# A change to a kernel

A Trainium2 kernel in raw Bass. Each change is traced through the code before it is run; then its result is given, and at the end why.

## The inputs

From the reference program:

~~~python
kernel_name = 'mk_recurrent_d1_jaxref_r8_d65e1a'
~~~

The reference program's inputs, by name, type and shape:

~~~text
L0_attn_x: float32 [4, 512, 128]
L0_attn_Wq: float32 [128, 4096]
L0_attn_Wk: float32 [128, 4096]
L0_attn_Wv: float32 [128, 4096]
L0_attn_Wo: float32 [4096, 128]
L0_attn_bo: float32 [128]
L0_ffn_wqkv: float32 [2, 128, 1536]
L0_ffn_q_scale: float32 [2, 64]
L0_ffn_k_scale: float32 [2, 64]
L0_ffn_wo: float32 [2, 512, 128]
L0_ffn_ln_g: float32 [2, 128]
L0_ffn_ln_b: float32 [2, 128]
L0_ffn_w1: float32 [2, 128, 682]
L0_ffn_b1: float32 [2, 682]
L0_ffn_w2: float32 [2, 341, 128]
L0_ffn_b2: float32 [2, 128]
~~~

## The kernel

This version passes the check below. Parts that the changes do not touch are left out, as marked.

~~~python
import concourse.bass as bass
from concourse import mybir
from contextlib import ExitStack
FP32 = mybir.dt.float32
I32 = mybir.dt.int32
ALU = mybir.AluOpType
ACT = mybir.ActivationFunctionType
AX_X = mybir.AxisListType.X
BATCH, SEQ, DIM = 4, 512, 128
TOKENS = BATCH * SEQ
P = 128
LH, LD = 64, 64
LSCALE = LD ** -0.5
LEPS = 1e-6
DEPTH, FH, FD, WIN = 2, 8, 64, 64
INNER = FH * FD
HID = int(DIM * 4 * 2 / 3)
QK_SCALE = 8.0
LN_EPS = 1e-5
NORM_FLOOR_SQ = 1e-24
MASKED = -1e30
RSQRT_GUESS = 0x5F3759DF + 1
CT = 64
CHUNKS = TOKENS // (2 * CT)
HALF = P // 2
QT = SEQ // P
UNITS = DEPTH * BATCH
HID_TILES = [(f * P, min(P, HID - f * P)) for f in range(-(-HID // P))]
LANES = 2
KEYS = WIN + P
def nth(i, per_turn, k=0):
    return i * per_turn + k + 1
def wait_alone(engine, semaphore, value):
    engine.wait_ge(semaphore, value)
    engine.nop(nofuse=True)
RSQRT_STEPS = 11
def rsqrt(nc, dve, y, x, work, stepped, before):
    steps = [lambda: nc.vector.tensor_scalar(work.bitcast(I32), x.bitcast(I32), 1, -1,
                                             ALU.logical_shift_right, ALU.bitwise_xor),
             lambda: nc.vector.tensor_scalar(y.bitcast(I32), work.bitcast(I32), RSQRT_GUESS, None, ALU.add)]
    for _ in range(3):
        steps += [lambda: nc.vector.scalar_tensor_tensor(out=work, in0=y, scalar=-0.5, in1=y,
                                                         op0=ALU.mult, op1=ALU.mult),
                  lambda: nc.vector.tensor_tensor(work, work, x, ALU.mult),
                  lambda: nc.vector.scalar_tensor_tensor(out=y, in0=work, scalar=1.5, in1=y,
                                                         op0=ALU.add, op1=ALU.mult)]
    for k, step in enumerate(steps):
        step().then_inc(stepped, 1)
        dve.wait_ge(stepped, before + k + 1)
def build(nc, x, wq, wk, wv, wo, bo, wqkv, q_scale, k_scale, fwo, ln_g, ln_b,
          w1, b1, w2, b2, rot, out):
    with ExitStack() as ctx:
        def sb(name, shape, dtype=FP32, scope=ctx):
            return scope.enter_context(nc.sbuf_tensor(name, shape, dtype))
        keep = {
# ... lines 56 to 60 left out
            "psum": ctx.enter_context(nc.psum_tensor("psum", [P, 8, 512], FP32)),
            "lin_w_in": ctx.enter_context(nc.semaphore("lin_w_in")),
# ... lines 63 to 69 left out
class GateWeights:
    W_DMAS = 2 + len(HID_TILES)
    VEC_DMAS = DEPTH * (2 + 3 + 2 * len(HID_TILES))
    VECS = 3 + 2 * len(HID_TILES)
    def __init__(self, nc, scope, wqkv, q_scale, k_scale, fwo, ln_g, ln_b, w1, b1, w2, b2, rot):
        def sb(name, shape):
            return scope.enter_context(nc.sbuf_tensor(name, shape, FP32))
        def sem(name):
            return scope.enter_context(nc.semaphore(name))
# ... lines 79 to 82 left out
        self.w2 = sb("w2_sb", [P, len(HID_TILES), DIM])
        self.qk_gain = sb("qk_gain", [P, DEPTH, 2, FD])
        self.vec = sb("vec_all", [P, DEPTH, self.VECS])
        self.rot = sb("rot_sb", [P, 2, 2, QT, FD])
        self.vec_zero = sem("vec_zero")
        self.tab_in, self.vec_in, self.wqkv_in, self.w_in = sem("tab_in"), sem("vec_in"), sem("wqkv_in"), sem("w_in")
    def load_layer(self, sp, layer, wait_for):
        wqkv, _, _, fwo, _, _, w1, _, w2, _, _ = self.dram
        wait_for("wqkv")
        sp.dma_start(self.wqkv[:, :], wqkv[layer]).then_inc(self.wqkv_in, 16)
        wait_for("fwo")
        sp.dma_start(self.fwo[:, :, :], fwo[layer].rearrange("(c p) n -> p c n", p=P)).then_inc(self.w_in, 16)
        wait_for("w1")
        sp.dma_start(self.w1[:, :], w1[layer]).then_inc(self.w_in, 16)
        wait_for("w2")
        for f, (f0, m) in enumerate(HID_TILES):
            sp.dma_start(self.w2[0:m, f, :], w2[layer][f0:f0 + m, :]).then_inc(self.w_in, 16)
    def load_first(self, sp):
        _, q_scale, k_scale, _, ln_g, ln_b, _, b1, _, b2, rot = self.dram
# ... lines 102 to 104 left out
        for layer in range(DEPTH):
# ... lines 106 to 108 left out
            for n, src in enumerate((ln_g, ln_b, b2)):
                sp.dma_start(self.vec[:, layer, n:n + 1], src[layer].unsqueeze(1)).then_inc(self.vec_in, 16)
            for part in range(2):
                for f, (f0, m) in enumerate(HID_TILES):
                    n = 3 + part * len(HID_TILES) + f
                    sp.dma_start(self.vec[0:m, layer, n:n + 1],
                                 b1[layer][part * HID + f0:part * HID + f0 + m].unsqueeze(1)).then_inc(self.vec_in, 16)
def normalise_input(nc, keep, x, weights):
    x_tok, xn_t, res, ident, psum = (keep[n] for n in ("x_tok", "xn_t", "res", "ident", "psum"))
    x_by_chunk = x.rearrange("b t d -> (b t) d").rearrange("(h c s) d -> h s c d", h=2, s=CT)
    with ExitStack() as ctx:
        def sb(name, shape):
            return ctx.enter_context(nc.sbuf_tensor(name, shape, FP32))
        def sem(name):
            return ctx.enter_context(nc.semaphore(name))
# ... lines 124 to 132 left out
        def per_token(row):
            return stat[:, row, :].unsqueeze(2).broadcast_to([P, CHUNKS, DIM])
        @block.sync
        def _(sp):
            for h in range(2):
                sp.dma_start(x_tok[h * HALF:(h + 1) * HALF, :, :], x_by_chunk[h]).then_inc(x_in, 16)
            weights.load_first(sp)
        @block.gpsimd
        def _(pool):
            nc.gpsimd.memset(weights.vec[:, :, :], 0.0).then_inc(weights.vec_zero, 1)
            nc.gpsimd.memset(ident[:, :], 0.0).then_inc(ident_zero, 1)
            pool.wait_ge(ident_zero, 1)
            nc.gpsimd.affine_select(out=ident[:, :], in_=ident[:, :], compare_op=ALU.not_equal, fill=1.0,
                                    base=0, pattern=[[-1, P]], channel_multiplier=1).then_inc(ident_ready, 1)
        @block.vector
        def _(dve):
            dve.wait_ge(x_in, 32)
            nc.vector.reduce_sum(stat[:, 0, :], x_tok[:, :, :], AX_X).then_inc(stat_step, 1)
            dve.wait_ge(stat_step, 1)
            nc.vector.tensor_scalar(stat[:, 1, :], stat[:, 0, :], 1.0 / DIM, None, ALU.mult).then_inc(stat_step, 1)
            dve.wait_ge(stat_step, 2)
            nc.vector.tensor_tensor(xc[:, :, :], x_tok[:, :, :], per_token(1), ALU.subtract).then_inc(centred, 1)
            dve.wait_ge(squared, 1)
            nc.vector.reduce_sum(stat[:, 2, :], xsq[:, :, :], AX_X).then_inc(stat_step, 1)
            dve.wait_ge(stat_step, 3)
            nc.vector.tensor_scalar(stat[:, 3, :], stat[:, 2, :], 1.0 / DIM, LN_EPS, ALU.mult, ALU.add) \
                .then_inc(stat_step, 1)
            dve.wait_ge(stat_step, 4)
            rsqrt(nc, dve, stat[:, 0, :], stat[:, 3, :], stat[:, 1, :], rsqrt_step, 0)
            nc.vector.tensor_tensor(xc[:, :, :], xc[:, :, :], per_token(0), ALU.mult).then_inc(xn_ready, 1)
            dve.wait_ge(xn_t_ready, CHUNKS // 4)
            nc.vector.tensor_copy(xn_t[:, :], res[:, :, :].rearrange("p b t -> p (b t)"))
        @block.scalar
        def _(act):
            act.wait_ge(centred, 1)
            nc.scalar.activation(xsq[:, :, :], xc[:, :, :], ACT.Square).then_inc(squared, 1)
            flat = res[:, :, :].rearrange("p b t -> p (b t)")
            by_chunk = flat.rearrange("p (h c s) -> p c h s", h=2, s=CT)
            for g in range(CHUNKS // 4):
                act.wait_ge(turned, g + 1)
                src = psum[:, g, :].rearrange("p (c h s) -> p c h s", c=4, h=2)
                nc.scalar.activation(by_chunk[:, 4 * g:4 * g + 4], src, ACT.Copy).then_inc(xn_t_ready, 1)
        @block.tensor
        def _(pe):
            pe.wait_ge(ident_ready, 1)
            pe.wait_ge(xn_ready, 1)
            for c in range(CHUNKS):
                turn = nc.tensor.transpose(psum[:, c // 4, (c % 4) * P:(c % 4 + 1) * P], xc[:, c, :], ident[:, :])
                if c % 4 == 3:
                    turn.then_inc(turned, 1)
def gate_branch(nc, keep, weights, lin_w):
    res, gate, ident, psum = (keep[n] for n in ("res", "gate", "ident", "psum"))
    with ExitStack() as ctx:
        def sb(name, shape):
            return ctx.enter_context(nc.sbuf_tensor(name, shape, FP32))
        def sem(name):
            return ctx.enter_context(nc.semaphore(name))
        wqkv_sb, fwo_sb, w1_sb, w2_sb = weights.wqkv, weights.fwo, weights.w1, weights.w2
        qk_gain, vec_all, rot_sb = weights.qk_gain, weights.vec, weights.rot
        vec_in, tab_in, wqkv_in, w_in = weights.vec_in, weights.tab_in, weights.wqkv_in, weights.w_in
        vec_sb = sb("vec_sb", [P, weights.VECS])
        lng_sb, lnb_sb, b2_sb = (vec_sb[:, n:n + 1] for n in range(3))
        b1_sb = vec_sb[:, 3:].rearrange("p (a f) -> p a f", a=2)
        rot_gain = sb("rot_gain", [P, 2, 2, QT, FD])
        mean_w = sb("mean_w", [P, P])
        mask = sb("mask", [P, 2, KEYS])
        h_t = sb("h_t", [P, LANES, SEQ])
        v_tok = sb("v_tok", [P, LANES, QT, INNER])
        k_t = sb("k_t", [P, LANES, FH // 2, WIN + SEQ])
        o_t = [sb("o_t", [P, FH // 2, SEQ]), gate[:, :, :].rearrange("p (n c) d -> p n (c d)", n=FH // 2)]
        qk_work = sb("qk_work", [P, 5 * 2 * INNER])
        qk_sq, qk_raw, qk_cos, qk_sin, qk_rot = (
            qk_work[:, n * 2 * INNER:(n + 1) * 2 * INNER].rearrange("p (h d) -> p h d", d=FD) for n in range(5))
        q_t = sb("q_t", [P, FH, P])
        qk_stat = sb("qk_stat", [P, 4, 2 * FH])
        s_mask = sb("s_mask", [P, FH, KEYS])
        prob = sb("prob", [P, FH, 2 * P])
        s_stat = sb("s_stat", [P, 4, FH])
        ln_stat = sb("ln_stat", [P, 3, QT])
        p_both = sb("p_both", [P, 2, FH, P])
        p_own, p_prev = p_both[:, 0], p_both[:, 1]
        h2 = [h_t[:, l, :] for l in range(LANES)]
        spare = [qk_work, p_both[:, :, :, :].rearrange("p a h n -> p (a h n)")]
        hc, hsq = ([spare[l][:, n * SEQ:(n + 1) * SEQ] for l in range(LANES)] for n in range(2))
        diag = hsq
        ffn = [qk_work[:, 4 * SEQ:7 * SEQ].rearrange("p (f n) -> p f n", n=SEQ),
               s_mask[:, :, :].rearrange("p h k -> p (h k)").rearrange("p (f n) -> p f n", n=SEQ)]
        consts = sem("consts")
        gain_ready = sem("gain_ready")
        h_ready, qkv_ready = sem("h_ready"), sem("qkv_ready")
        sq_ready, v_ready, ss_ready, floor_ready = sem("sq_ready"), sem("v_ready"), sem("ss_ready"), sem("floor_ready")
        raw_ready, cos_ready, sin_ready, sum_ready, rot_ready = (
            sem("raw_ready"), sem("cos_ready"), sem("sin_ready"), sem("sum_ready"), sem("rot_ready"))
        qk_turned, qt_ready, kt_ready = sem("qk_turned"), sem("qt_ready"), sem("kt_ready")
        sim_ready, masked_ready, negmax_ready = sem("sim_ready"), sem("masked_ready"), sem("negmax_ready")
        exp_ready, rsum_ready, prob_ready = sem("exp_ready"), sem("rsum_ready"), sem("prob_ready")
        p_turned, p_kept, prev_kept = sem("p_turned"), sem("p_kept"), sem("prev_kept")
        pv_ready, ot_ready, wo_ready = sem("pv_ready"), sem("ot_ready"), sem("wo_ready")
        res_mid, h2_ready, mean_ready, hc_ready = sem("res_mid"), sem("h2_ready"), sem("mean_ready"), sem("hc_ready")
        hsq_ready, var_ready, rstd_ready, hn_ready = (sem("hsq_ready"), sem("var_ready"),
                                                      sem("rstd_ready"), sem("hn_ready"))
        hidden_ready, hln_ready, gelu_ready, ffn_ready = (sem("hidden_ready"), sem("hln_ready"),
                                                          sem("gelu_ready"), sem("ffn_ready"))
        rsqrt_step, ln_rsqrt_step, diag_ready = sem("rsqrt_step"), sem("ln_rsqrt_step"), sem("diag_ready")
        var_kept = sem("var_kept")
        w2_ready, unit_done = sem("w2_ready"), sem("unit_done")
        silu_ready, gate_turned, gate_ready = sem("silu_ready"), sem("gate_turned"), sem("gate_ready")
        block = ctx.enter_context(nc.Block())
        NF = len(HID_TILES)
        VEC_DMAS, W_DMAS = weights.VEC_DMAS, weights.W_DMAS
        PAIRS_OF_SEQ = BATCH // LANES
        SPLIT_F = 1
        TILES = LANES * QT
        STEPS = 2 * TILES
        HH = FH // 2
        LANE_BANK = [2, 7]
        G_BANK = [0, 3, 5]
        A_BANK = [1, 4, 6]
        def slot_bank(s):
            return 3 + 2 * (s % 2)
        TURN_BANK = slot_bank(0)
        def heads(s):
            return slice((s % 2) * HH, (s % 2 + 1) * HH)
        @block.sync
        def _(sp):
            for n, src in enumerate(lin_w):
                sp.dma_start(keep["lin_w"][:, n, :], src).then_inc(keep["lin_w_in"], 16)
            with sp.Fori(1, DEPTH) as layer:
                before = layer * PAIRS_OF_SEQ - 1
                last_use = {"wqkv": (qkv_ready, nth(before, TILES, TILES - 1)),
                            "fwo": (wo_ready, nth(before, LANES, LANES - 1)),
                            "w1": (hidden_ready, nth(before, LANES * NF, LANES * NF - 1)),
                            "w2": (w2_ready, nth(before, LANES, LANES - 1))}
                weights.load_layer(sp, layer, lambda name: sp.wait_ge(*last_use[name]))
        @block.gpsimd
        def _(pool):
            nc.gpsimd.memset(mean_w[:, :], 1.0 / DIM).then_inc(consts, 1)
            nc.gpsimd.memset(k_t[:, :, :, 0:WIN], 0.0).then_inc(consts, 1)
            nc.gpsimd.memset(prob[:, :, 0:WIN], 0.0).then_inc(consts, 1)
            nc.gpsimd.memset(mask[:, :, :], 0.0).then_inc(consts, 1)
            nc.gpsimd.memset(q_t[:, :, :], 0.0).then_inc(consts, 1)
            pool.wait_ge(consts, 5)
            nc.gpsimd.affine_select(out=mask[:, :, :], in_=mask[:, :, :], compare_op=ALU.is_ge, fill=MASKED,
                                    base=0, pattern=[[0, 2], [1, KEYS]], channel_multiplier=-1).then_inc(consts, 1)
            pool.wait_ge(consts, 6)
            nc.gpsimd.affine_select(out=mask[:, :, :], in_=mask[:, :, :], compare_op=ALU.is_ge, fill=MASKED,
                                    base=WIN, pattern=[[0, 2], [-1, KEYS]], channel_multiplier=1).then_inc(consts, 1)
            pool.wait_ge(consts, 7)
            nc.gpsimd.memset(mask[:, 0, 0:WIN], MASKED).then_inc(consts, 1)
            with pool.Fori(0, UNITS // LANES) as u:
                def rotate(g):
                    pool.wait_ge(raw_ready, nth(u, TILES, g))
                    if g:
                        pool.wait_ge(sum_ready, nth(u, TILES, g - 1))
                    for half in range(2):
                        to = slice(half * 32, half * 32 + 32)
                        of = slice(32 - half * 32, 64 - half * 32)
                        table = rot_gain[:, 1, :, g // LANES, to].unsqueeze(2).broadcast_to([P, 2, FH, 32])
                        part = nc.gpsimd.tensor_tensor(
                            qk_sin[:, :, to].rearrange("p (a h) d -> p a h d", a=2),
                            qk_raw[:, :, of].rearrange("p (a h) d -> p a h d", a=2), table, ALU.mult)
                    part.then_inc(sin_ready, 1)
                def add_parts(g):
                    pool.wait_ge(cos_ready, nth(u, TILES, g))
                    pool.wait_ge(sin_ready, nth(u, TILES, g))
                    nc.gpsimd.tensor_tensor(qk_cos, qk_cos, qk_sin, ALU.add).then_inc(sum_ready, 1)
                def scale(s):
                    pool.wait_ge(rsum_ready, nth(u, STEPS, s))
                    nc.gpsimd.tensor_tensor(prob[:, heads(s), WIN:], prob[:, heads(s), WIN:],
                                            s_stat[:, 3, heads(s)].unsqueeze(2).broadcast_to([P, HH, KEYS]),
                                            ALU.mult).then_inc(prob_ready, 1)
                rotate(0)
                add_parts(0)
                rotate(1)
                for g in range(TILES):
                    scale(2 * g)
                    if g + 1 < TILES:
                        add_parts(g + 1)
                    scale(2 * g + 1)
                    if g + 2 < TILES:
                        rotate(g + 2)
        @block.scalar
        def _(act):
            act.wait_ge(consts, 8)
            def square_and_values(u, g):
                act.wait_ge(qkv_ready, nth(u, TILES, g))
                if g:
                    act.wait_ge(cos_ready, nth(u, TILES, g - 1))
                    act.wait_ge(sin_ready, nth(u, TILES, g - 1))
                    act.wait_ge(ss_ready, nth(u, TILES, g - 1))
                qk = psum[:, 0:2, :].rearrange("p a n -> p (a n)")
                nc.scalar.activation(qk_raw.rearrange("p h d -> p (h d)"), qk, ACT.Copy).then_inc(raw_ready, 1)
                nc.scalar.activation(qk_sq.rearrange("p h d -> p (h d)"), qk, ACT.Square).then_inc(sq_ready, 1)
                nc.scalar.activation(v_tok[:, g % LANES, g // LANES, :], psum[:, 2, :], ACT.Copy).then_inc(v_ready, 1)
            def keep_turned_q(u, g):
                act.wait_ge(qk_turned, nth(u, TILES, g))
                for odd in range(2):
                    rows = slice(odd * HALF, (odd + 1) * HALF)
                    last = nc.scalar.activation(q_t[rows, odd::2, :],
                                                psum[rows, TURN_BANK, :].rearrange("p (h n) -> p h n", n=P), ACT.Copy)
                last.then_inc(qt_ready, 1)
            def exponentials(u, s):
                act.wait_ge(negmax_ready, nth(u, STEPS, s))
                for h in range(heads(s).start, heads(s).stop):
                    e = nc.scalar.activation(prob[:, h, WIN:], s_mask[:, h, :], ACT.Exp,
                                             bias=s_stat[:, 0, h:h + 1],
                                             accum_out=s_stat[:, 2, h:h + 1])
                e.then_inc(exp_ready, 1)
            def keep_turned_p(u, s):
                act.wait_ge(p_turned, nth(u, STEPS, s))
                own = nc.scalar.activation(p_own[:, heads(s), :].rearrange("p h n -> p (h n)"),
                                           psum[:, slot_bank(s), :], ACT.Copy)
                if s // 2 >= LANES and s % 2:
                    own = nc.scalar.activation(p_prev[:, heads(s), :].rearrange("p h n -> p (h n)"),
                                               psum[:, slot_bank(s) + 1, :], ACT.Copy)
                own.then_inc(p_kept, 1)
            def square_centred(u, l):
                act.wait_ge(hc_ready, nth(u, LANES, l))
                nc.scalar.activation(hsq[l], hc[l], ACT.Square).then_inc(hsq_ready, 1)
            def gain_and_bias(u, l):
                act.wait_ge(hn_ready, nth(u, LANES, l))
                nc.scalar.activation(h2[l], hc[l], ACT.Identity, bias=lnb_sb[:, 0:1],
                                     scale=lng_sb[:, 0:1]).then_inc(hln_ready, 1)
            def gelu(u, l, tiles=range(NF)):
                for f in tiles:
                    m = HID_TILES[f][1]
                    act.wait_ge(hidden_ready, nth(u, LANES * NF, l * NF + f))
                    nc.scalar.activation(ffn[l][0:m, f, :], psum[0:m, G_BANK[f], :], ACT.Gelu,
                                         bias=b1_sb[0:m, 1, f:f + 1]).then_inc(gelu_ready, 1)
            with act.Fori(0, DEPTH) as layer:
                with act.Fori(0, PAIRS_OF_SEQ) as b:
                    u = layer * PAIRS_OF_SEQ + b
                    square_and_values(u, 0)
# ... lines 366 to 382 left out
                    gelu(u, 1)
            act.wait_ge(unit_done, UNITS)
            by_chunk = res[:, :, :].rearrange("p b t -> p (b t)").rearrange("p (h c s) -> p c h s", h=2, s=CT)
            chunks = v_tok[:, 0].rearrange("p b t -> p (b t)").rearrange("p (c h s) -> p c h s", h=2, s=CT)
            nc.scalar.activation(chunks, by_chunk, ACT.Silu).then_inc(silu_ready, 1)
            for g in range(CHUNKS // 4):
                act.wait_ge(gate_turned, g + 1)
                nc.scalar.activation(gate[:, 4 * g:4 * g + 4, :].rearrange("p c n -> p (c n)"), psum[:, g, :],
                                     ACT.Copy).then_inc(gate_ready, 1)
        @block.vector
        def _(dve):
            dve.wait_ge(tab_in, 16)
            dve.wait_ge(vec_in, VEC_DMAS * 16)
            dve.wait_ge(consts, 8)
            def shift_into(dst, src):
                nc.vector.tensor_copy(dst[0:HALF, :], src[0:HALF])
                nc.vector.memset(dst[HALF:P, 0:1], 0.0)
                return nc.vector.tensor_copy(dst[HALF:P, 1:SEQ], src[HALF:P, 0:SEQ - 1])
            def sum_squares(u, g):
                dve.wait_ge(sq_ready, nth(u, TILES, g))
                nc.vector.reduce_sum(qk_stat[:, 0, :], qk_sq, AX_X).then_inc(ss_ready, 1)
            def inverse_norms(u, g):
                dve.wait_ge(ss_ready, nth(u, TILES, g))
                nc.vector.tensor_scalar(qk_stat[:, 2, :], qk_stat[:, 0, :], NORM_FLOOR_SQ, None, ALU.max) \
                    .then_inc(floor_ready, 1)
                dve.wait_ge(floor_ready, nth(u, TILES, g))
                rsqrt(nc, dve, qk_stat[:, 1, :], qk_stat[:, 2, :], qk_stat[:, 3, :], rsqrt_step,
                      (u * TILES + g) * RSQRT_STEPS)
            def cosine_part(u, g):
                dve.wait_ge(raw_ready, nth(u, TILES, g))
                table = rot_gain[:, 0, :, g // LANES, :].unsqueeze(2).broadcast_to([P, 2, FH, FD])
                nc.vector.tensor_tensor(qk_cos.rearrange("p (a h) d -> p a h d", a=2),
                                        qk_raw.rearrange("p (a h) d -> p a h d", a=2), table,
                                        ALU.mult).then_inc(cos_ready, 1)
            def normalise(u, g):
                dve.wait_ge(sum_ready, nth(u, TILES, g))
                nc.vector.tensor_tensor(qk_rot, qk_cos, qk_stat[:, 1, :].unsqueeze(2).broadcast_to([P, 2 * FH, FD]),
                                        ALU.mult).then_inc(rot_ready, 1)
            def mask_and_max(u, s):
                t = s // 2 // LANES
                dve.wait_ge(sim_ready, nth(u, STEPS, s))
                banks = psum[:, slot_bank(s):slot_bank(s) + 2, 0:2 * KEYS].rearrange("p a (h k) -> p a h k", k=KEYS)
                nc.vector.tensor_tensor(
                    s_mask[:, heads(s), :].rearrange("p (a h) k -> p a h k", h=2), banks,
                    mask[:, min(t, 1), :].unsqueeze(1).unsqueeze(1).broadcast_to([P, 2, 2, KEYS]),
                    ALU.add).then_inc(masked_ready, 1)
                dve.wait_ge(masked_ready, nth(u, STEPS, s))
                nc.vector.tensor_reduce(s_stat[:, 0, heads(s)], s_mask[:, heads(s), :], AX_X, ALU.max,
                                        negate=True).then_inc(negmax_ready, 1)
            def inverse_sums(u, s):
                dve.wait_ge(exp_ready, nth(u, STEPS, s))
                nc.vector.reciprocal(s_stat[:, 3, heads(s)], s_stat[:, 2, heads(s)]).then_inc(rsum_ready, 1)
            def keep_turned_k(u, g):
                lane, t = g % LANES, g // LANES
                dve.wait_ge(qk_turned, nth(u, TILES, g))
                nc.vector.tensor_copy(k_t[:, lane, :, WIN + t * P:WIN + (t + 1) * P],
                                      psum[:, TURN_BANK + 1, :].rearrange("p (h n) -> p h n", n=P)).then_inc(kt_ready, 1)
            def keep_prev(u, g):
                if g >= LANES:
                    s = 2 * g
                    dve.wait_ge(p_turned, nth(u, STEPS, s))
                    nc.vector.tensor_copy(p_prev[:, heads(s), :].rearrange("p h n -> p (h n)"),
                                          psum[:, slot_bank(s) + 1, :]).then_inc(prev_kept, 1)
            def keep_outputs(u, s):
                g = s // 2
                lane, t = g % LANES, g // LANES
                dve.wait_ge(pv_ready, nth(u, STEPS, s))
                pairs = slice((s % 2) * HH // 2, (s % 2 + 1) * HH // 2)
                nc.vector.tensor_copy(o_t[lane][:, pairs, t * P:(t + 1) * P],
                                      psum[:, 7, :].rearrange("p (h n) -> p h n", n=P)[:, pairs]).then_inc(ot_ready, 1)
            def add_attention(u, l, x):
                dve.wait_ge(wo_ready, nth(u, LANES, l))
                nc.vector.tensor_tensor(x, x, psum[:, LANE_BANK[l], :], ALU.add).then_inc(res_mid, 1)
                wait_alone(dve, res_mid, nth(u, LANES, l))
                shift_into(h2[l], x).then_inc(h2_ready, 1)
            def centre(u, l):
                dve.wait_ge(mean_ready, nth(u, LANES, l))
                nc.vector.tensor_tensor(hc[l], h2[l], psum[:, LANE_BANK[l], :], ALU.subtract).then_inc(hc_ready, 1)
            def inverse_deviation(u, l):
                dve.wait_ge(var_ready, nth(u, LANES, l))
                nc.vector.tensor_scalar(ln_stat[:, 0, :], psum[:, LANE_BANK[l], 0:QT], LN_EPS, None, ALU.add) \
                    .then_inc(var_kept, 1)
                dve.wait_ge(var_kept, nth(u, LANES, l))
                rsqrt(nc, dve, ln_stat[:, 1, :], ln_stat[:, 0, :], ln_stat[:, 2, :], ln_rsqrt_step,
                      (u * LANES + l) * RSQRT_STEPS)
                nc.vector.scalar_tensor_tensor(
                    out=diag[l].rearrange("p (t n) -> p t n", n=P),
                    in0=ln_stat[:, 1, :].unsqueeze(2).broadcast_to([P, QT, P]), scalar=float(DIM),
                    in1=ident[:, :].unsqueeze(1).broadcast_to([P, QT, P]), op0=ALU.mult, op1=ALU.mult) \
                    .then_inc(diag_ready, 1)
            def divide_by_deviation(u, l):
                dve.wait_ge(rstd_ready, nth(u, LANES, l))
                nc.vector.tensor_tensor(hc[l], hc[l], psum[:, LANE_BANK[l], :], ALU.mult).then_inc(hn_ready, 1)
            def apply_gate(u, l, tiles):
                for f in tiles:
                    m = HID_TILES[f][1]
                    dve.wait_ge(gelu_ready, nth(u, LANES * NF, l * NF + f))
                    nc.vector.scalar_tensor_tensor(out=ffn[l][0:m, f, :], in0=psum[0:m, A_BANK[f], :],
                                                   scalar=b1_sb[0:m, 0, f:f + 1], in1=ffn[l][0:m, f, :],
                                                   op0=ALU.add, op1=ALU.mult).then_inc(ffn_ready, 1)
            def add_feed_forward(u, l, x):
                dve.wait_ge(w2_ready, nth(u, LANES, l))
                nc.vector.scalar_tensor_tensor(out=x, in0=psum[:, LANE_BANK[l], :], scalar=b2_sb[:, 0:1],
                                               in1=x, op0=ALU.add, op1=ALU.add).then_inc(unit_done, 1)
            with dve.Fori(0, DEPTH) as layer:
                nc.vector.tensor_copy(vec_sb[:, :], vec_all[:, layer, :])
                for n in range(2):
                    gain = qk_gain[:, layer, n, :].unsqueeze(1)
                    nc.vector.tensor_tensor(rot_gain[:, 0, n], rot_sb[:, 0, n], gain.broadcast_to([P, QT, FD]), ALU.mult)
                    for half in range(2):
                        to = slice(half * 32, half * 32 + 32)
                        of = slice(32 - half * 32, 64 - half * 32)
                        last = nc.vector.tensor_tensor(rot_gain[:, 1, n, :, to], rot_sb[:, 1, n, :, to],
                                                       gain[:, :, of].broadcast_to([P, QT, 32]), ALU.mult)
                last.then_inc(gain_ready, 1)
                wait_alone(dve, gain_ready, layer + 1)
                with dve.Fori(0, PAIRS_OF_SEQ) as b:
                    u = layer * PAIRS_OF_SEQ + b
                    x = [res[:, b * LANES + l, :] for l in range(LANES)]
                    for l in range(LANES):
                        shift_into(h_t[:, l, :], x[l]).then_inc(h_ready, 1)
                    cosine_part(u, 0)
                    sum_squares(u, 0)
                    inverse_norms(u, 0)
                    normalise(u, 0)
                    keep_turned_k(u, 0)
                    for g in range(TILES):
                        mask_and_max(u, 2 * g)
                        if g:
                            keep_outputs(u, 2 * g - 1)
                        if g + 1 < TILES:
                            cosine_part(u, g + 1)
                        inverse_sums(u, 2 * g)
                        mask_and_max(u, 2 * g + 1)
                        if g + 1 < TILES:
                            sum_squares(u, g + 1)
                        keep_prev(u, g)
                        inverse_sums(u, 2 * g + 1)
                        if g + 1 < TILES:
                            inverse_norms(u, g + 1)
                            normalise(u, g + 1)
                        else:
                            add_attention(u, 0, x[0])
                        keep_outputs(u, 2 * g)
                        if g + 1 < TILES:
                            keep_turned_k(u, g + 1)
                    keep_outputs(u, STEPS - 1)
# ... lines 530 to 536 left out
                    divide_by_deviation(u, 1)
                    apply_gate(u, 0, range(SPLIT_F, NF))
                    apply_gate(u, 1, range(NF))
                    add_feed_forward(u, 0, x[0])
                    add_feed_forward(u, 1, x[1])
                    wait_alone(dve, unit_done, nth(u, LANES, LANES - 1))
        @block.tensor
        def _(pe):
            pe.wait_ge(consts, 8)
            def project(u, g):
                lane, t = g % LANES, g // LANES
                if g < LANES:
                    pe.wait_ge(h_ready, nth(u, LANES, lane))
                if g:
                    pe.wait_ge(sq_ready, nth(u, TILES, g - 1))
                    pe.wait_ge(v_ready, nth(u, TILES, g - 1))
                for n in range(3):
                    last = nc.tensor.matmul(psum[:, n, :], h_t[:, lane, t * P:(t + 1) * P],
                                            wqkv_sb[:, n * INNER:(n + 1) * INNER], start=True, stop=True)
                last.then_inc(qkv_ready, 1)
            def turn_qk(u, g):
                pe.wait_ge(rot_ready, nth(u, TILES, g))
                for n in range(2):
                    for pair in range(FH // 2):
                        pairs = qk_rot[:, n * FH + 2 * pair:n * FH + 2 * pair + 2, :]
                        last = nc.tensor.transpose(psum[:, TURN_BANK + n, pair * P:(pair + 1) * P],
                                                   pairs.rearrange("p h d -> p (h d)"), ident[:, :])
                last.then_inc(qk_turned, 1)
            def turned_p_kept(u, s):
                pe.wait_ge(p_kept, nth(u, STEPS, s))
                if s // 2 >= LANES and s % 2 == 0:
                    pe.wait_ge(prev_kept, nth(u, TILES - LANES, s // 2 - LANES))
# ... lines 569 to 581 left out
            def turn_probabilities(u, s):
                pe.wait_ge(prob_ready, nth(u, STEPS, s))
                for n in range(HH):
                    h = (s % 2) * HH + n
                    last = nc.tensor.transpose(psum[:, slot_bank(s), n * P:(n + 1) * P], prob[:, h, P:2 * P], ident[:, :])
                    if s // 2 >= LANES:
                        last = nc.tensor.transpose(psum[:, slot_bank(s) + 1, n * P:(n + 1) * P], prob[:, h, 0:P],
                                                   ident[:, :])
                last.then_inc(p_turned, 1)
            def times_values(u, s):
# ... lines 592 to 596 left out
                for n in range(HH):
                    h = (s % 2) * HH + n
                    o = psum[(h % 2) * HALF:(h % 2 + 1) * HALF, 7, (h // 2) * P:(h // 2 + 1) * P]
                    last = nc.tensor.matmul(o, v_tok[:, lane, t, h * FD:(h + 1) * FD], p_own[:, h, :],
                                            start=True, stop=(t == 0))
                    if t:
                        last = nc.tensor.matmul(o, v_tok[:, lane, t - 1, h * FD:(h + 1) * FD], p_prev[:, h, :],
                                                start=False, stop=True)
                last.then_inc(pv_ready, 1)
            def project_attention(u, l, layer):
                if l == 0:
                    pe.wait_ge(w_in, nth(layer, W_DMAS * 16, W_DMAS * 16 - 1))
                pe.wait_ge(ot_ready, nth(u, STEPS, 2 * (TILES - LANES + l) + 1))
                for pair in range(FH // 2):
                    last = nc.tensor.matmul(psum[:, LANE_BANK[l], :], fwo_sb[:, pair, :], o_t[l][:, pair, :],
                                            start=(pair == 0), stop=(pair == FH // 2 - 1))
                last.then_inc(wo_ready, 1)
            def average(of, ready, done, l):
                pe.wait_ge(*ready)
                nc.tensor.matmul(psum[:, LANE_BANK[l], :], mean_w[:, :], of[l], start=True, stop=True).then_inc(done, 1)
            def variance(u, l):
                pe.wait_ge(hsq_ready, nth(u, LANES, l))
                for t in range(QT):
                    last = nc.tensor.matmul(psum[:, LANE_BANK[l], t:t + 1], hsq[l][:, t * P:(t + 1) * P],
                                            mean_w[:, 0:1], start=True, stop=True)
                last.then_inc(var_ready, 1)
            def hidden(u, l, tiles):
                pe.wait_ge(hln_ready, nth(u, LANES, l))
                for f in tiles:
                    f0, m = HID_TILES[f]
                    if l:
                        pe.wait_ge(ffn_ready, nth(u, LANES * NF, (l - 1) * NF + f))
                    nc.tensor.matmul(psum[0:m, G_BANK[f], :], w1_sb[:, HID + f0:HID + f0 + m], h2[l],
                                     start=True, stop=True)
                    nc.tensor.matmul(psum[0:m, A_BANK[f], :], w1_sb[:, f0:f0 + m], h2[l],
                                     start=True, stop=True).then_inc(hidden_ready, 1)
            def project_hidden(u, l):
                for f, (f0, m) in enumerate(HID_TILES):
                    pe.wait_ge(ffn_ready, nth(u, LANES * NF, l * NF + f))
                    last = nc.tensor.matmul(psum[:, LANE_BANK[l], :], w2_sb[0:m, f, :], ffn[l][0:m, f, :],
                                            start=(f == 0), stop=(f == NF - 1))
                last.then_inc(w2_ready, 1)
# ... lines 639 to 679 left out
def linear_branch(nc, keep, wo, bo, out):
    x_tok, xn_t, gate, psum, lin_w = (keep[n] for n in ("x_tok", "xn_t", "gate", "psum", "lin_w"))
    NG = 4
    GH = LH // NG
    NT = 8
    GT = CT // NT
    Y_PIECE = LD // 4
    Y_BANK = 6
    UNITS_OF_TURN = [("k", 0), ("q", 0), ("k", 1), ("q", 1), ("k", 2), ("q", 2), ("k", 3), ("q", 3),
                     ("v", 0), ("v", 1), ("v", 2), ("v", 3)] + [("out", g) for g in range(NT)]
    SLOT_OF = {unit: n % 3 for n, unit in enumerate(UNITS_OF_TURN)}
    PER = {"k": NG, "q": NG, "v": NG, "out": NT}
    WEIGHT = {"q": 0, "k": 1, "v": 2}
    with ExitStack() as ctx:
        def sb(name, shape, dtype=FP32):
            return ctx.enter_context(nc.sbuf_tensor(name, shape, dtype))
        def sem(name):
            return ctx.enter_context(nc.semaphore(name))
# ... lines 698 to 717 left out
        def slot(kind, g):
            first = 2 * SLOT_OF[kind, g]
            return psum[:, first:first + 2, :].rearrange("p a c -> p (a c)")
        def by_head(kind, g):
            return slot(kind, g).rearrange("p (n s) -> p n s", s=CT)
        def by_token(g):
            return slot("out", g).rearrange("p (s c) -> p s c", c=P)
        @block.sync
        def _(sp):
            rows = wo.rearrange("(i j) n -> i j n", j=LD)
            for h in range(2):
                sp.dma_start(wo_sb[h * HALF:(h + 1) * HALF, :, :], rows).then_inc(wo_in, 16)
            sp.dma_start(bo_sb[:, :], bo.partition_broadcast(P)).then_inc(wo_in, 16)
            out_by_chunk = out.rearrange("b t d -> (b t) d").rearrange("(h c s) d -> h c s d", h=2, s=CT)
            for c in range(CHUNKS):
                sp.wait_ge(o_ready, c + 1)
                for h in range(2):
                    sp.dma_start(out_by_chunk[h, c], x_tok[h * HALF:(h + 1) * HALF, c, :]).then_inc(stored, 16)
            sp.wait_ge(stored, CHUNKS * 2 * 16)
        @block.gpsimd
        def _(pool):
            nc.gpsimd.memset(eps_sb[:, :], LEPS / LSCALE).then_inc(eps_ready, 1)
            pool.wait_ge(wo_in, 3 * 16)
            def sum_heads(t):
                pool.wait_ge(taken["k"], nth(t, NG, NG - 1))
                for k, n in enumerate((8, 4, 2)):
                    nc.gpsimd.tensor_tensor(k_acc[:, 0:n, :], k_acc[:, 0:n, :], k_acc[:, n:2 * n, :], ALU.add) \
                        .then_inc(tree_step, 1)
                    pool.wait_ge(tree_step, nth(t, 4, k))
                nc.gpsimd.tensor_tensor(k_sum[:, :], k_acc[:, 0, :], k_acc[:, 1, :], ALU.add).then_inc(tree_step, 1)
                pool.wait_ge(tree_step, nth(t, 4, 3))
                if t:
                    pool.wait_ge(filled["out"], nth(t - 1, NT, NT - 1))
                nc.gpsimd.tensor_copy(v_s[:, :, LD:LD + 1], k_sum[:, :].unsqueeze(2)).then_inc(ksum_ready, 1)
            def finish(c):
                pool.wait_ge(y_taken, c + 1)
                nc.gpsimd.tensor_tensor(y_step[:, 0, :], y_sb[:, :], bo_sb[:, :], ALU.add).then_inc(y_chain, 1)
                pool.wait_ge(y_chain, nth(c, 2))
                nc.gpsimd.tensor_tensor(y_step[:, 1, :], y_step[:, 0, :], gate[:, c, :], ALU.mult).then_inc(y_chain, 1)
                pool.wait_ge(y_chain, nth(c, 2, 1))
                nc.gpsimd.tensor_tensor(x_tok[:, c, :], y_step[:, 1, :], x_tok[:, c, :], ALU.add).then_inc(o_ready, 1)
            for t in range(CHUNKS):
                sum_heads(t)
                if t:
                    finish(t - 1)
            finish(CHUNKS - 1)
        @block.scalar
        def _(act):
            act.wait_ge(eps_ready, 1)
            def take_q(t, g):
                act.wait_ge(filled["q"], nth(t, NG, g))
                nc.scalar.activation(q_s[:, :, g * GH:(g + 1) * GH], by_head("q", g).rearrange("p n s -> p s n"),
                                     ACT.Relu).then_inc(taken["q"], 1)
            def take_denominators(t, g):
                act.wait_ge(filled["out"], nth(t, NT, g))
                if g < 4 and t:
                    act.wait_ge(recip_ready, nth(t - 1, NT // 2, NT // 2 - 2 + g // 2))
                if g >= 4:
                    act.wait_ge(recip_ready, nth(t, NT // 2, g // 2 - 2))
                nc.scalar.activation(denom[:, g // 2 % 2, g % 2, :], by_token(g)[:, :, LD], ACT.Identity,
                                     bias=eps_sb[:, 0:1]).then_inc(denom_ready, 1)
            def take_y(c):
                act.wait_ge(y_filled, c + 1)
                if c:
                    act.wait_ge(o_ready, c)
                nc.scalar.activation(y_sb[:, :], psum[:, Y_BANK, 0:DIM], ACT.Copy).then_inc(y_taken, 1)
            for t in range(CHUNKS):
                for g in range(NG):
                    take_q(t, g)
                if t:
                    take_y(t - 1)
                for g in range(NT):
                    take_denominators(t, g)
            take_y(CHUNKS - 1)
        @block.vector
        def _(dve):
            def sum_k(t, g):
                dve.wait_ge(filled["k"], nth(t, NG, g))
                if g == 0:
                    if t:
                        dve.wait_ge(ksum_ready, t)
                    nc.vector.tensor_scalar(k_acc[:, :, :], by_head("k", g), 0.0, None, ALU.max).then_inc(taken["k"], 1)
                else:
                    dve.wait_ge(taken["k"], nth(t, NG, g - 1))
                    nc.vector.scalar_tensor_tensor(out=k_acc[:, :, :], in0=by_head("k", g), scalar=0.0,
                                                   in1=k_acc[:, :, :], op0=ALU.max, op1=ALU.add) \
                        .then_inc(taken["k"], 1)
            def scale_v(t, g):
                dve.wait_ge(ksum_ready, t + 1)
                dve.wait_ge(filled["v"], nth(t, NG, g))
                nc.vector.tensor_tensor(v_s[:, :, g * GH:(g + 1) * GH], by_head("v", g).rearrange("p n s -> p s n"),
                                        k_sum[:, :].unsqueeze(2).broadcast_to([P, CT, GH]),
                                        ALU.mult).then_inc(taken["v"], 1)
            def invert(t, m):
                dve.wait_ge(denom_ready, nth(t, NT, 2 * m + 1))
                nc.vector.reciprocal(recip[:, m % 2, :, :], denom[:, m % 2, :, :]).then_inc(recip_ready, 1)
                dve.wait_ge(recip_ready, nth(t, NT // 2, m))
            def take_out(t, g):
                s0 = g * GT
                if t and g == 0:
                    dve.wait_ge(y_filled, t)
                by = recip[:, g // 2 % 2, g % 2, :]
                nc.vector.tensor_tensor(o_s[:, :, s0:s0 + GT], by_token(g)[:, :, 0:LD].rearrange("p s j -> p j s"),
                                        by.unsqueeze(1).broadcast_to([P, LD, GT]), ALU.mult).then_inc(taken["out"], 1)
            for t in range(CHUNKS):
                for g in range(NG):
                    sum_k(t, g)
                for g in range(NG):
                    scale_v(t, g)
                for m in range(NT // 2):
                    invert(t, m)
                    take_out(t, 2 * m)
                    take_out(t, 2 * m + 1)
        @block.tensor
        def _(pe):
            def slot_free(kind, g, t):
                place = UNITS_OF_TURN.index((kind, g))
                for back in range(1, len(UNITS_OF_TURN)):
                    before = UNITS_OF_TURN[place - back]
                    if SLOT_OF[before] == SLOT_OF[kind, g]:
                        break
                turn = t if place >= back else t - 1
                if turn >= 0:
                    pe.wait_ge(taken[before[0]], nth(turn, PER[before[0]], before[1]))
            def project(kind, g, t):
                slot_free(kind, g, t)
                for n in range(GH):
                    i = g * GH + n
                    for h in range(2):
                        last = nc.tensor.matmul(by_head(kind, g)[h * HALF:(h + 1) * HALF, n, :],
                                                lin_w[:, WEIGHT[kind], i * LD:(i + 1) * LD],
                                                xn_t[:, h * TOKENS // 2 + t * CT:h * TOKENS // 2 + (t + 1) * CT],
                                                start=True, stop=True)
                last.then_inc(filled[kind], 1)
            def pair_products(g, t):
                slot_free("out", g, t)
                if g == 0:
                    pe.wait_ge(taken["q"], nth(t, NG, NG - 1))
                    pe.wait_ge(taken["v"], nth(t, NG, NG - 1))
                for n in range(GT):
                    s = g * GT + n
                    for h in range(2):
                        rows = slice(h * HALF, (h + 1) * HALF)
                        last = nc.tensor.matmul(by_token(g)[rows, n, 0:LD + 1], q_s[rows, s, :], v_s[rows, s, 0:LD + 1],
                                                start=True, stop=True)
                last.then_inc(filled["out"], 1)
            def project_out(c, piece):
# ... lines 865 to 870 left out
                for j in range(piece * Y_PIECE, (piece + 1) * Y_PIECE):
                    for h in range(2):
                        rows = slice(h * HALF, (h + 1) * HALF)
                        last = nc.tensor.matmul(psum[rows, Y_BANK, 0:DIM], o_s[rows, j, :], wo_sb[rows, j, :],
                                                start=(j == 0), stop=(j == LD - 1))
# ... lines 876 to 896 left out
def rotary_tables():
    import numpy as np
    f32 = np.float32
    half = np.arange(0, FD, 2, dtype=f32)
    inv_freq = (f32(1.0) / np.power(f32(10000.0), half / f32(FD), dtype=f32)).astype(f32)
    t = np.arange(SEQ, dtype=f32)
    freqs = t[:, None] * inv_freq[None, :]
    freqs = np.concatenate([freqs, freqs], axis=-1)
    base = (half + f32(0.4 * FD)) / f32(1.4 * FD)
    power = (t - SEQ // 2) / f32(WIN // 2)
    scale = np.power(base[None, :], power[:, None], dtype=f32)
    scale = np.concatenate([scale, scale], axis=-1)
    sign = np.where(np.arange(FD) < FD // 2, -1.0, 1.0).astype(f32)
    cos, sin = np.cos(freqs).astype(f32), np.sin(freqs).astype(f32) * sign
    q_side = scale * f32(QK_SCALE)
    tables = np.stack([np.stack([cos * q_side, cos / scale]), np.stack([sin * q_side, sin / scale])])
    tables = tables.reshape(2, 2, QT, P, FD).transpose(3, 0, 1, 2, 4)
    return np.ascontiguousarray(tables.reshape(P, -1).astype(f32))
_INS = ["L0_attn_x", "L0_attn_Wq", "L0_attn_Wk", "L0_attn_Wv", "L0_attn_Wo", "L0_attn_bo",
        "L0_ffn_wqkv", "L0_ffn_q_scale", "L0_ffn_k_scale", "L0_ffn_wo", "L0_ffn_ln_g", "L0_ffn_ln_b",
        "L0_ffn_w1", "L0_ffn_b1", "L0_ffn_w2", "L0_ffn_b2"]
def kernel(**inputs):
# ... lines 919 to 924 left out
    for name in _INS:
        a = _np.ascontiguousarray(inputs[name])
        arrays[f"in_{name}"] = a
        args.append(nc.dram_tensor(f"in_{name}", a.shape, _mybir.dt.from_np(a.dtype), kind="ExternalInput").ap())
    tables = rotary_tables()
    arrays["rotary"] = tables
    args.append(nc.dram_tensor("rotary", tables.shape, _mybir.dt.float32, kind="ExternalInput").ap())
    args.append(nc.dram_tensor("out_0", (BATCH, SEQ, DIM), _mybir.dt.float32, kind="ExternalOutput").ap())
# ... lines 933 to 936 left out
~~~

## The check

Each version is built for the chip and then run in the instruction-level simulator with its race detector on. The run must end, and the outputs must be finite and agree with the reference within bounds. A version can fail by a data race, a semaphore race, a deadlock, NaN or inf, wrong values, a read of memory that it has not written, or a refusal by the build. The simulator fills memory that was never written with NaN and refuses most reads of bytes that still belong to an earlier tile. The race detector takes semaphore waits and drains, with what follows from them, as order. Queue order serves between TensorE's matmuls and transposes, except in the row-tile case below; on another engine it does not order a compute instruction's write after an earlier compute instruction's read, whatever the distance. It also counts as data races, when nothing orders them, two engines on one PSUM bank and 32-partition quadrant, reads included; two matmuls from different row tiles of one tiling mode into one bank and quadrant; and two Pool instructions in which different Q7 cores both read or both write the same 16 partitions, the cores being counted from each operand's start partition. A wait on an engine's compute instruction covers its earlier compute instructions. Most reads of SBUF or PSUM bytes last written under another tensor's name are refused, padding included.

## Change 1, to the kernel above

~~~diff
--- before.py
+++ after.py
@@ -201,7 +201,7 @@
         k_t = sb("k_t", [P, LANES, FH // 2, WIN + SEQ])
         o_t = [sb("o_t", [P, FH // 2, SEQ]), gate[:, :, :].rearrange("p (n c) d -> p n (c d)", n=FH // 2)]
         qk_work = sb("qk_work", [P, 5 * 2 * INNER])
-        qk_sq, qk_raw, qk_cos, qk_sin, qk_rot = (
+        qk_sq, _, qk_cos, qk_sin, qk_rot = (
             qk_work[:, n * 2 * INNER:(n + 1) * 2 * INNER].rearrange("p (h d) -> p h d", d=FD) for n in range(5))
         q_t = sb("q_t", [P, FH, P])
         qk_stat = sb("qk_stat", [P, 4, 2 * FH])
@@ -221,8 +221,7 @@
         gain_ready = sem("gain_ready")
         h_ready, qkv_ready = sem("h_ready"), sem("qkv_ready")
         sq_ready, v_ready, ss_ready, floor_ready = sem("sq_ready"), sem("v_ready"), sem("ss_ready"), sem("floor_ready")
-        raw_ready, cos_ready, sin_ready, sum_ready, rot_ready = (
-            sem("raw_ready"), sem("cos_ready"), sem("sin_ready"), sem("sum_ready"), sem("rot_ready"))
+        sin_ready, sum_ready, rot_ready = sem("sin_ready"), sem("sum_ready"), sem("rot_ready")
         qk_turned, qt_ready, kt_ready = sem("qk_turned"), sem("qt_ready"), sem("kt_ready")
         sim_ready, masked_ready, negmax_ready = sem("sim_ready"), sem("masked_ready"), sem("negmax_ready")
         exp_ready, rsum_ready, prob_ready = sem("exp_ready"), sem("rsum_ready"), sem("prob_ready")
@@ -280,20 +279,7 @@
             pool.wait_ge(consts, 7)
             nc.gpsimd.memset(mask[:, 0, 0:WIN], MASKED).then_inc(consts, 1)
             with pool.Fori(0, UNITS // LANES) as u:
-                def rotate(g):
-                    pool.wait_ge(raw_ready, nth(u, TILES, g))
-                    if g:
-                        pool.wait_ge(sum_ready, nth(u, TILES, g - 1))
-                    for half in range(2):
-                        to = slice(half * 32, half * 32 + 32)
-                        of = slice(32 - half * 32, 64 - half * 32)
-                        table = rot_gain[:, 1, :, g // LANES, to].unsqueeze(2).broadcast_to([P, 2, FH, 32])
-                        part = nc.gpsimd.tensor_tensor(
-                            qk_sin[:, :, to].rearrange("p (a h) d -> p a h d", a=2),
-                            qk_raw[:, :, of].rearrange("p (a h) d -> p a h d", a=2), table, ALU.mult)
-                    part.then_inc(sin_ready, 1)
                 def add_parts(g):
-                    pool.wait_ge(cos_ready, nth(u, TILES, g))
                     pool.wait_ge(sin_ready, nth(u, TILES, g))
                     nc.gpsimd.tensor_tensor(qk_cos, qk_cos, qk_sin, ALU.add).then_inc(sum_ready, 1)
                 def scale(s):
@@ -301,27 +287,20 @@
                     nc.gpsimd.tensor_tensor(prob[:, heads(s), WIN:], prob[:, heads(s), WIN:],
                                             s_stat[:, 3, heads(s)].unsqueeze(2).broadcast_to([P, HH, KEYS]),
                                             ALU.mult).then_inc(prob_ready, 1)
-                rotate(0)
                 add_parts(0)
-                rotate(1)
                 for g in range(TILES):
                     scale(2 * g)
                     if g + 1 < TILES:
                         add_parts(g + 1)
                     scale(2 * g + 1)
-                    if g + 2 < TILES:
-                        rotate(g + 2)
         @block.scalar
         def _(act):
             act.wait_ge(consts, 8)
             def square_and_values(u, g):
                 act.wait_ge(qkv_ready, nth(u, TILES, g))
                 if g:
-                    act.wait_ge(cos_ready, nth(u, TILES, g - 1))
-                    act.wait_ge(sin_ready, nth(u, TILES, g - 1))
                     act.wait_ge(ss_ready, nth(u, TILES, g - 1))
                 qk = psum[:, 0:2, :].rearrange("p a n -> p (a n)")
-                nc.scalar.activation(qk_raw.rearrange("p h d -> p (h d)"), qk, ACT.Copy).then_inc(raw_ready, 1)
                 nc.scalar.activation(qk_sq.rearrange("p h d -> p (h d)"), qk, ACT.Square).then_inc(sq_ready, 1)
                 nc.scalar.activation(v_tok[:, g % LANES, g // LANES, :], psum[:, 2, :], ACT.Copy).then_inc(v_ready, 1)
             def keep_turned_q(u, g):
@@ -408,12 +387,20 @@
                 dve.wait_ge(floor_ready, nth(u, TILES, g))
                 rsqrt(nc, dve, qk_stat[:, 1, :], qk_stat[:, 2, :], qk_stat[:, 3, :], rsqrt_step,
                       (u * TILES + g) * RSQRT_STEPS)
-            def cosine_part(u, g):
-                dve.wait_ge(raw_ready, nth(u, TILES, g))
+            def rotate(u, g):
+                dve.wait_ge(sq_ready, nth(u, TILES, g))
+                of_psum = psum[:, 0:2, :].rearrange("p a (h d) -> p a h d", d=FD)
+                if g:
+                    dve.wait_ge(rot_ready, nth(u, TILES, g - 1))
                 table = rot_gain[:, 0, :, g // LANES, :].unsqueeze(2).broadcast_to([P, 2, FH, FD])
-                nc.vector.tensor_tensor(qk_cos.rearrange("p (a h) d -> p a h d", a=2),
-                                        qk_raw.rearrange("p (a h) d -> p a h d", a=2), table,
-                                        ALU.mult).then_inc(cos_ready, 1)
+                nc.vector.tensor_tensor(qk_cos.rearrange("p (a h) d -> p a h d", a=2), of_psum, table, ALU.mult)
+                for half in range(2):
+                    to = slice(half * 32, half * 32 + 32)
+                    of = slice(32 - half * 32, 64 - half * 32)
+                    table = rot_gain[:, 1, :, g // LANES, to].unsqueeze(2).broadcast_to([P, 2, FH, 32])
+                    part = nc.vector.tensor_tensor(qk_sin[:, :, to].rearrange("p (a h) d -> p a h d", a=2),
+                                                   of_psum[:, :, :, of], table, ALU.mult)
+                part.then_inc(sin_ready, 1)
             def normalise(u, g):
                 dve.wait_ge(sum_ready, nth(u, TILES, g))
                 nc.vector.tensor_tensor(qk_rot, qk_cos, qk_stat[:, 1, :].unsqueeze(2).broadcast_to([P, 2 * FH, FD]),
@@ -501,7 +488,7 @@
                     x = [res[:, b * LANES + l, :] for l in range(LANES)]
                     for l in range(LANES):
                         shift_into(h_t[:, l, :], x[l]).then_inc(h_ready, 1)
-                    cosine_part(u, 0)
+                    rotate(u, 0)
                     sum_squares(u, 0)
                     inverse_norms(u, 0)
                     normalise(u, 0)
@@ -511,7 +498,7 @@
                         if g:
                             keep_outputs(u, 2 * g - 1)
                         if g + 1 < TILES:
-                            cosine_part(u, g + 1)
+                            rotate(u, g + 1)
                         inverse_sums(u, 2 * g)
                         mask_and_max(u, 2 * g + 1)
                         if g + 1 < TILES:
@@ -549,6 +536,7 @@
                     pe.wait_ge(h_ready, nth(u, LANES, lane))
                 if g:
                     pe.wait_ge(sq_ready, nth(u, TILES, g - 1))
+                    pe.wait_ge(sin_ready, nth(u, TILES, g - 1))
                     pe.wait_ge(v_ready, nth(u, TILES, g - 1))
                 for n in range(3):
                     last = nc.tensor.matmul(psum[:, n, :], h_t[:, lane, t * P:(t + 1) * P],
~~~

### Trace

1. Hunks in order.
 - `qk_raw` is no longer named; `qk_work` keeps its size, so columns 1024:2048 fall idle there.
 - Semaphores `raw_ready` and `cos_ready` go.
 - Pool loses `rotate` and its waits on `raw_ready` and `sum_ready`; `add_parts` keeps only the `sin_ready` wait.
 - ACT's `square_and_values` loses the waits on `cos_ready` and `sin_ready`, and the Copy to `qk_raw`.
 - DVE's `cosine_part` becomes `rotate`: three `tensor_tensor` instructions reading PSUM banks 0 and 1, writing `qk_cos` and `qk_sin`.
 - Two call sites are renamed.
 - PE's `project` gains a wait on `sin_ready` for g-1.

2. Operand legality. `of_psum` is `psum[:, 0:2, :]` viewed as [128, 2, 8, 64]. The table is [128, 2, 64] with `unsqueeze(2)` broadcast to [128, 2, 8, 64]. The output is `qk_cos` [128, 16, 64] split to the same shape. For the halves, `of_psum[:, :, :, of]` is [128, 2, 8, 32], and so are the table and `qk_sin[:, :, to]`. One input lies in PSUM and the other in SBUF. The Trainium skill's PSUM page limits a VectorE instruction to one PSUM tensor input, and that is kept. The outputs are SBUF fp32 and all operands start at partition 0. Pool touches no PSUM. `mask_and_max` already reads two banks through a view with as many dimensions.

3. Index values. For half 0, `to` = 0:32 and `of` = 32:64; for half 1, `to` = 32:64 and `of` = 0:32. The table is `rot_gain[:, 1, :, g // LANES, to]`, as in the removed Pool code. `a` = 0 is bank 0 (q) and `a` = 1 is bank 1 (k), in the order that `qk_raw` had after flattening. The values are the same.

4. Do ACT and DVE meet in banks 0 and 1? ACT reads them in the Square, which increments `sq_ready`; DVE begins with `dve.wait_ge(sq_ready, nth(u, TILES, g))`. At u=0, g=0 that is 1; at u=0, g=4 it is 5; at u=3, g=7 it is 32. ACT's following value Copy reads bank 2 and may overlap DVE, but in another bank. ACT's next Square follows `qkv_ready` for g+1, whose matmul waited for `sin_ready` for g. No collision arises there.

5. Can PE overwrite banks 0 and 1 under DVE? `project(u, g)` for g > 0 waits `sin_ready` at nth(u, 8, g-1), put on the last DVE part. Under the check, that covers the cosine part and the first half. Between `project` calls, the printed attention code uses banks 3 to 6 (`slot_bank` 3 or 5, plus one) and bank 7. After g=7, `hidden` writes banks 0 and 1 only after `hln_ready`, which depends on `hn_ready`, incremented by DVE later than `rotate(u, 7)`. At the next u, `project(u, 0)` waits `h_ready`, incremented by DVE after its `unit_done` wait. DVE's `apply_gate` read of bank 1 is covered through the same chain. This read is closed at both ends.

6. Overwriting `qk_cos` and `qk_sin`. `rotate(u, g+1)` waits `rot_ready` for g. That increment sits on `normalise(g)`, which reads `qk_cos` and itself waited for Pool's `sum_ready` for g. Pool's reads of both buffers and its write of `qk_cos` are therefore finished. At g=1 the value is 1; at u=1, g=4 it is 12. The producing `normalise` is earlier in DVE program order, so the wait cannot block.

7. The g=0 case has no such wait. `ffn[0]` occupies `qk_work` columns 2048:3584, which covers all `qk_cos` (2048:3072) and half of `qk_sin` (3072:4096). Its last reader is PE's `project_hidden`, ending in `w2_ready`; DVE waits for that in `add_feed_forward`, then for `unit_done` through `wait_alone`. The upper columns of `qk_sin` were last read by Pool's add of g=7, covered by `sum_ready` before `normalise`. The old accesses are ordered.

8. Does Pool read finished data? `add_parts` waits `sin_ready` for g, now a DVE increment. The cosine instruction has no increment of its own but precedes `part` on the same engine, so the wait covers it. The one wait replaces both old ones. Successive adds on Pool are separated through DVE's `sum_ready` wait.

9. Did the removed ACT waits guard anything else? They protected `qk_raw` against its two readers. For `qk_sq`, the reader is `sum_squares`, and `ss_ready` for g-1 remains. `v_tok` is protected by `qkv_ready`, a PE increment after earlier PE reads. The first `qk_sq` write of a new u follows `qkv_ready`, hence `h_ready` and the end of DVE's previous unit; ACT's own reads of `hc[0]` end before `hln_ready`, which PE consumed.

10. Is `rot_gain` safe at the layer change? DVE rewrites it at layer 1. The reads in `rotate` end in `sin_ready`, which Pool waits for before `sum_ready`, which DVE waits for in `normalise`. The last read at u=1, g=7 is thus observed before the rewrite. The first reads come after `wait_alone(dve, gain_ready, layer + 1)`. Moving the sine work off Pool leaves no Pool reader of this table.

11. Semaphores. `sin_ready` has one incrementer, DVE, once per tile: 8 per u and 32 in all. Its waiters are Pool with nth(u, 8, g) and PE with nth(u, 8, g-1). There is no clear and no second source. `rot_ready` and `sq_ready` gain only a waiter each.

12. Deadlock. For g=0: `project(0)`, ACT Square, DVE `rotate(0)`, Pool add, DVE `normalise(0)`; this closes in order. `project(1)` needs `rotate(0)`. `project(2)` needs `rotate(1)`, which on DVE stands behind `mask_and_max(0)`, so scores of step 0 must precede `project(2)` on PE. In the middle, `project(5)` needs `rotate(4)`, behind `mask_and_max(6)` and `keep_outputs(5)`. If `project(g+1)` is issued one tile ahead, during tile g, these belong to tile g-1 and earlier, and the wait is met. For the last, `project(7)` needs `rotate(6)`, behind step 10 and output 9. The PE loop is left out, as is the order inside ACT's loop; no printed line shows a project two tiles ahead. On Pool, add(g+1) after scale(2g) needs `rotate(g+1)`, which DVE issues before `inverse_sums(2g)`; no cycle.

13. Stale names. No printed line still uses `qk_raw`, `raw_ready` or `cos_ready`. The idle columns are not read: `hc[0]` and `hsq[0]` lie in 0:1024 and `ffn[0]` starts at 2048.

14. Weighing. No fault follows from the printed lines. The riskiest new access is DVE's direct read of banks 0 and 1; it is closed against ACT by the `sq_ready` wait and against PE by the added `sin_ready` wait. The remaining doubt is the unprinted PE issue order, where a project placed too early would hang. A pass is forecast.

Verdict before the run: it passes the check (chance of passing: 86 in 100).

### Result

The version passed the check. It also gave the right result on a Trainium2 chip.

## Why change 1 passed

A near version failed with a data race:

~~~text
PsumBankConflict: PSUM bank conflict (core 0): Activation READ(psum) and the earlier DVE READ(psum) both use PSUM bank 0, partitions 0-31, and nothing orders them: the earlier instruction is DVE instruction #34 and engine Activation is only synchronized with DVE instructions through #28.
Prior Instruction I-722 : DVE TensorTensor out=[dt.float32@qk_work_set+3104:[[5120, 128], [64, 16], [1, 32]]] in=[dt.float32@psum_set:[[4096, 128], [64, 16], [1, 32]], dt.float32@rot_gain_set+544:[[1024, 128], [256, 2], [0, 8], [1, 32]]] op=AluOpType.mult  update:S[sin_ready]++1
[cut]
~~~

From that version to this one:

~~~diff
--- before.py
+++ after.py
@@ -202,5 +202,5 @@
         o_t = [sb("o_t", [P, FH // 2, SEQ]), gate[:, :, :].rearrange("p (n c) d -> p n (c d)", n=FH // 2)]
         qk_work = sb("qk_work", [P, 5 * 2 * INNER])
-        qk_sq, qk_raw, qk_cos, qk_sin, qk_rot = (
+        qk_sq, _, qk_cos, qk_sin, qk_rot = (
             qk_work[:, n * 2 * INNER:(n + 1) * 2 * INNER].rearrange("p (h d) -> p h d", d=FD) for n in range(5))
         q_t = sb("q_t", [P, FH, P])
@@ -389,5 +389,5 @@
                       (u * TILES + g) * RSQRT_STEPS)
             def rotate(u, g):
-                dve.wait_ge(qkv_ready, nth(u, TILES, g))
+                dve.wait_ge(sq_ready, nth(u, TILES, g))
                 of_psum = psum[:, 0:2, :].rearrange("p a (h d) -> p a h d", d=FD)
                 if g:
~~~

The change replaces the rotary reads of the SBUF copy `qk_raw`, the cosine's on DVE and the sine's on Pool, with DVE reads of PSUM banks 0 and 1, which ACT also reads in its `ACT.Square`. The easiest break is two readers in one bank. The rule is in the Trainium skill's PSUM page and in the check: two engines on one bank and quadrant collide, reads included.

`dve.wait_ge(sq_ready, nth(u, TILES, g))` makes DVE start after that Square. In the other direction, `pe.wait_ge(sin_ready, nth(u, TILES, g - 1))` holds the next matmuls, and ACT's next Square follows their `qkv_ready`.

The near version waited on `qkv_ready`, the event ACT itself waits for, so both engines were released together. Its message names an Activation read and DVE instruction #34, both on bank 0. The DVE side is the second sine half: output +3104 is 3072 + 32, and table offset +544 is 512 + 32, so the tile is 0 or 1. The ACT instruction is not named; it is likely the Square. The spare name `qk_raw` in the near version is inert.

Old data in `qk_cos` and `qk_sin` is held by `dve.wait_ge(rot_ready, nth(u, TILES, g - 1))` and, at g = 0, by the end of the previous unit. The near version on a chip is not run; the skill page gives that overlap as `PSUM_COLLISION`.

The trace in hindsight. Step 4 decided it: it put ACT's Square before DVE's reads through `sq_ready`, and the next Square after them through `sin_ready` and `qkv_ready`. Step 5 closed PE's overwrite, and steps 6 and 7 the reuse of the buffers. Recounted: `sq_ready` at u=3, g=7 is 32; `rot_ready` at u=1, g=4 is 12; `ffn[0]` spans 2048:3584. Step 12 rested on the left-out PE loop and ACT order, with a project assumed at most one tile ahead; the pass settles that the issue order does not hang in the simulator, and the chip result was also right.

To carry over. When a VectorE read moves from an SBUF copy to the PSUM bank that ScalarE also reads, check that it waits for ScalarE's read, or ScalarE's read for it, and not only for the matmul, and that the next matmul into the bank waits for the new reader.
